# A change to a kernel

A Trainium2 kernel in Tile. Each change is traced through the code before it is run; then its result is given, and at the end why.

## The inputs

From the reference program:

~~~python
kernel_name = 'mk_adaln_d1_jaxref_r4_6d898b'
~~~

The reference program's inputs, by name, type and shape:

~~~text
L0_attn_x: float32 [2, 2048, 256]
L0_attn_qkv_w: float32 [768, 256]
L0_attn_qkv_b: float32 [768]
L0_attn_proj_w: float32 [256, 256]
L0_attn_proj_b: float32 [256]
L0_ffn_gate_w: float32 [8, 256]
L0_ffn_gate_b: float32 [8]
L0_ffn_expert_bias: float32 [8]
L0_ffn_w1: float32 [8, 256, 1024]
L0_ffn_b1: float32 [8, 1024]
L0_ffn_w2: float32 [8, 1024, 256]
L0_ffn_b2: float32 [8, 256]
L0_c: float32 [2, 256]
L0_wmod: float32 [256, 1536]
~~~

## The kernel

This version passes the check below.

~~~python
from contextlib import ExitStack
import numpy as np
import concourse.bass as bass
import concourse.tile as tile
from concourse import mybir
from concourse.bass import ds, ts
from concourse.masks import make_identity
from concourse._compat import with_exitstack
F32 = mybir.dt.float32
F32R = mybir.dt.float32r
I32 = mybir.dt.int32
AF = mybir.ActivationFunctionType
ALU = mybir.AluOpType
AX = mybir.AxisListType
NOSYNC = mybir.DependencyInfo(mybir.DependencyClass.NoSync, mybir.DependencyReason.DATA)
PSUM = bass.MemoryType.PSUM
DRAM = bass.MemoryType.DRAM
P = 128
B, N, C = 2, 2048, 256
H, D = 16, 16
NC2 = C // P
QB = 512
NQB = N // QB
TB = QB // P
NKT = N // P
NG = 4
KD = D + 1
KS = 3 * D
E, FF = 8, 1024
EP = 32
NF = FF // P
NTOK = B * N
NTT = NTOK // P
NEARLY = NTOK - 2 * QB
SOME = -(-(NEARLY // P - 2 * E + 1) // 2)
LEFT = (NTT + E - 1 - 2 * SOME) // 2
PAIRS = LEFT
SINGLES = (NTT + E - 1 - 2 * SOME + E) // 2 - LEFT
W1ROW = NC2 * FF + NF
W2ROW = NF * C + C
NOBODY = 2.0 * NTOK
EPS = 1e-5
SCALE = D**-0.5
SKEW = 5
FASTU = 29
LATE = 2
POOL_W1 = 0
POOL_W2 = 1
UPF = 4
POOL_H = 0
QUIET = 2
QUIET_TO = 13
WAIT = 4
LEAD = 18
@with_exitstack
def adaln_block_kernel(ctx: ExitStack, tc: tile.TileContext, d: dict, out: bass.AP):
    nc = tc.nc
    def dram(shape, name):
        return dpool.tile(shape, F32, tag=name, name=name)
    dpool = ctx.enter_context(tc.tile_pool(name="scratch", bufs=1, space=DRAM))
    kd = [dram([H, 2, D // 2, 2, N], f"kd{b}") for b in range(B)]
    qd = [dram([H, 2, D // 2, 2, N], f"qd{b}") for b in range(B)]
    vd = [dram([NG, P, NKT, 4 * KD], f"vd{b}") for b in range(B)]
    hx = [dram([n, 2 * C], f"hx{n}") for n in (NEARLY, NTOK)]
    perm = dram([E * NTOK + P, 1], "perm")
    const = ctx.enter_context(tc.tile_pool(name="const", bufs=1))
    def ctile(shape, name, dtype=F32, pool=const):
        return pool.tile(shape, dtype, tag=name, name=name)
    cT = ctile([P, NC2, B], "cT")
    nc.sync.dma_start(out=cT, in_=d["cT"])
    ident = ctile([P, P], "ident")
    make_identity(nc, ident)
    mhalf = ctile([P, TB], "mhalf")
    nc.gpsimd.memset(mhalf, -0.5)
    xsrc = d["x"].rearrange("(i t p) c -> i p t c", t=TB, p=P)
    mods = ctile([P, 2, NC2, B], "mods")
    sb_row = [ctile([P, C], f"sb{b}") for b in range(B)]
    cb_row = [ctile([P, C], f"cb{b}") for b in range(B)]
    gapb = [ctile([P, C], f"gapb{b}") for b in range(B)]
    gb0 = ctile([P, C], "gb0")
    gbd = ctile([P, C], "gbd")
    cum = ctile([P, E], "cum")
    nc.gpsimd.memset(cum, 0.0)
    gw = ctile([P, NC2, EP], "gw")
    gbias = ctile([P, 2, E], "gbias")
    ebase = ctile([P, E], "ebase")
    tri = ctile([P, P], "tri")
    ones = ctile([P, P], "ones")
    nc.gpsimd.memset(ones, 1.0)
    tokid = ctile([P, NTT], "tokid")
    rev = ctile([P, E], "rev")
    ap_ = ctx.enter_context(tc.tile_pool(name="attn_w", bufs=1))
    wk1 = ctx.enter_context(tc.tile_pool(name="work1", bufs=1))
    wk2 = ctx.enter_context(tc.tile_pool(name="work2", bufs=2))
    wk3 = ctx.enter_context(tc.tile_pool(name="work3", bufs=3))
    wk4 = ctx.enter_context(tc.tile_pool(name="work4", bufs=4))
    ptp = ctx.enter_context(tc.tile_pool(name="pt", bufs=8))
    ps_s = ctx.enter_context(tc.tile_pool(name="ps_s", bufs=3, space=PSUM))
    ps_m = ctx.enter_context(tc.tile_pool(name="ps_m", bufs=3, space=PSUM))
    ps_av = ctx.enter_context(tc.tile_pool(name="ps_av", bufs=1, space=PSUM))
    ps_w = ctx.enter_context(tc.tile_pool(name="ps_w", bufs=1, space=PSUM))
    prep = ExitStack()
    pr1 = prep.enter_context(tc.tile_pool(name="prep1", bufs=1))
    pr2 = prep.enter_context(tc.tile_pool(name="prep2", bufs=2))
    def atile(shape, name, dtype=F32):
        return ap_.tile(shape, dtype, tag=name, name=name)
    start_turn = [0]
    starting = ["wsmsmsm"]
    def wtile(name, shape=(P, QB)):
        if starting[0]:
            start_turn[0] += 1
            tag = starting[0][start_turn[0] % len(starting[0])]
            pool = {"w": ps_w, "s": ps_s, "m": ps_m}[tag]
        else:
            pool, tag = ps_w, "w"
        return pool.tile(list(shape), F32, tag=tag, name=name)
    av = ps_av.tile([P, QB], F32, tag="av", name="av")
    nc.vector.memset(av, 0.0)
    def ptile(shape, name, dtype=F32):
        return pr1.tile(shape, dtype, tag=name, name=name)
    wqk = [ptile([P, NC2, 4, P], f"wqk{i}", F32R) for i in range(2)]
    bqk = ptile([P, 4], "bqk")
    wv = [ptile([P, NC2, C], f"wv{i}", F32R) for i in range(2)]
    vtmp = ptile([P, NG, TB, 4, KD], "vtmp")
    pwg = [atile([P, NC2, C], f"pwg{b}") for b in range(B)]
    kst = [atile([P, 2, N], f"kst{i}", F32R) for i in range(2)]
    vst = [atile([P, NKT, 4, KD], f"vst{i}") for i in range(2)]
    qst = [atile([P, 2, 2, QB], f"qst{i}", F32R) for i in range(3)]
    nmx = atile([P, P], "nmx")
    for i in range(2):
        nc.vector.memset(qst[i].bitcast(F32), 0.0)
        nc.gpsimd.memset(kst[i].bitcast(F32), 1.0)
    wcol = wk1.tile([P, NC2, 2 * C], F32, tag="T", name="wcol")
    wsrc = d["wmod"].rearrange("(k p) m -> p k m", p=P)
    nc.scalar.dma_start(out=wcol, in_=wsrc[:, :, 0 : 2 * C])
    xin, css, exps, rotated = {}, {}, [], []
    def load_x(i, key, pool=wk3, tag="x"):
        xin[key] = pool.tile([P, TB, C], F32, tag=tag, name="x")
        one = nc.sync.dma_start(out=xin[key], in_=xsrc[i])
        if exps:
            tc.add_manual_dep(one.ins, exps[0].name, NOSYNC, reason="order")
    def load_cs(blk, to=None):
        if to is None:
            to = pr2.tile([P, 2, QB], F32, tag="cs", name="cs")
        css[blk] = to
        nc.sync.dma_start(out=css[blk], in_=d["cs"][:, :, ts(blk, QB)])
    load_x(0, ("x", 0))
    wqk32 = pr2.tile([P, NC2, 4, P], F32, tag="t0", name="wqk32")
    nc.scalar.dma_start(out=wqk32, in_=d["wqk"])
    load_cs(0)
    nc.sync.dma_start(out=bqk, in_=d["bqk"])
    load_x(1, ("x", 1))
    spare = wk1.tile([P, 2 * TB, C], F32, tag="dd", name="spare")
    wv32 = spare[:, 0:NC2]
    load_cs(1, spare[:, TB:].rearrange("p (r a) c -> p r (a c)", r=2))
    load_x(2, ("x", 2))
    load_cs(2)
    nc.sync.dma_start(out=wv32, in_=d["wv"])
    def split(dst, src, eng):
        nc.scalar.copy(dst[0], src)
        eng.tensor_tensor(dst[1], src, dst[0].bitcast(F32), ALU.subtract)
    sc = ctile([P, NC2, B], "sc")
    nc.scalar.activation(sc, cT, AF.Exp, scale=-1.0)
    nc.vector.tensor_scalar_add(sc, sc, 1.0)
    nc.vector.reciprocal(sc, sc)
    nc.vector.tensor_mul(sc, cT, sc)
    pm = wtile("pm", (P, 2, NC2, B))
    for i in range(2):
        for ch in range(NC2):
            for k in range(NC2):
                nc.tensor.matmul(
                    pm[:, i, ch, :], wcol[:, k, ds(i * C + ch * P, P)], sc[:, k, :],
                    start=(k == 0), stop=(k == NC2 - 1),
                )
    nc.vector.tensor_copy(mods[:, 0], pm[:, 0])
    nc.vector.tensor_scalar_add(mods[:, 1], pm[:, 1], 1.0)
    def mod_rows():
        wrow = wk1.tile([P, NC2, 4 * C], F32, tag="dd", name="wrow")
        nc.sync.dma_start(out=wrow, in_=wsrc[:, :, 2 * C :])
        pw = pr2.tile([P, NC2, C], F32, tag="hi", name="pw")
        nc.sync.dma_start(out=pw, in_=d["pw"])
        tmp = pr2.tile([P, 4, C], F32, tag="t0", name="tmp")
        tmp2 = pr2.tile([P, 2, C], F32, tag="t1", name="tmp2")
        pb = tmp[:, 3, :]
        nc.sync.dma_start(out=pb, in_=d["pb"].partition_broadcast(P))
        vbT = ptile([P, NC2], "vbT")
        nc.sync.dma_start(out=vbT, in_=d["vbT"])
        scb = wk1.tile([P, NC2, B, P], F32, tag="T", name="scb")
        nc.gpsimd.tensor_copy(scb, sc.unsqueeze(3).to_broadcast([P, NC2, B, P]))
        vbb = tmp2[:, 0, :].rearrange("p (k n) -> p k n", k=NC2)
        nc.gpsimd.tensor_copy(vbb, vbT.unsqueeze(2).to_broadcast([P, NC2, P]))
        for dst, name in ((gw, "gw"), (tri, "tri"), (tokid, "tokid")):
            nc.sync.dma_start(out=dst, in_=d[name])
        for dst, name in ((ebase, "ebase"), (rev, "rev")):
            nc.sync.dma_start(out=dst, in_=d[name].partition_broadcast(P))
        nc.sync.dma_start(out=gbias[:, 0, :], in_=d["gate_b"].partition_broadcast(P))
        nc.sync.dma_start(out=gbias[:, 1, :], in_=d["expert_bias"].partition_broadcast(P))
        yield
        for b in range(B):
            for kind in range(4):
                pg = wtile("pg", (P, C))
                for k in range(NC2):
                    nc.tensor.matmul(
                        pg, scb[:, k, b, :], wrow[:, k, ts(kind, C)],
                        start=(k == 0), stop=(k == NC2 - 1),
                    )
                if kind in (0, 3):
                    g = tmp[:, 0, :] if kind == 0 else (gb0, gbd)[b]
                    sgn = tmp[:, 1, :]
                    mag = tmp[:, 2, :]
                    nc.scalar.copy(g, pg)
                    nc.vector.tensor_scalar(sgn, g, 0.0, None, ALU.is_ge)
                    nc.gpsimd.tensor_scalar(sgn, sgn, 2.0, -1.0, ALU.mult, ALU.add)
                    nc.vector.scalar_tensor_tensor(mag, g, -1.0, g, ALU.mult, ALU.max)
                    nc.vector.scalar_tensor_tensor(g, mag, 0.25, sgn, ALU.max, ALU.mult)
                    if kind == 0:
                        nc.gpsimd.tensor_tensor(
                            pwg[b], pw, g.unsqueeze(1).to_broadcast([P, NC2, C]), ALU.mult
                        )
                        nc.gpsimd.tensor_tensor(gapb[b], pb, g, ALU.mult)
                        yield
                        pv = wtile("pv", (P, C))
                        for k in range(NC2):
                            nc.tensor.matmul(
                                pv, vbb[:, k, :], pwg[b][:, k, :],
                                start=(k == 0), stop=(k == NC2 - 1),
                            )
                        nc.vector.tensor_tensor(gapb[b], gapb[b], pv, ALU.add)
                elif kind == 1:
                    nc.scalar.copy(sb_row[b], pg)
                else:
                    nc.scalar.activation(cb_row[b], pg, AF.Identity, bias=1.0)
                yield
        nc.gpsimd.tensor_tensor(gbd, gbd, gb0, ALU.subtract)
        nobody = tmp2[:, 1, :]
        nc.gpsimd.memset(nobody, NOBODY)
        nc.sync.dma_start(
            out=perm[0 : E * NTOK, :].rearrange("(p r) o -> p (r o)", p=P), in_=nobody
        )
        nc.sync.dma_start(out=perm[E * NTOK :, :], in_=nobody[:, 0:1])
    scattered = {}
    def scatter(key, **args):
        one = nc.gpsimd.indirect_dma_start(**args).ins
        for other in scattered.setdefault(key, []):
            tc.declare_no_dep(one, other, reason="different rows")
        scattered[key].append(one)
    load_x(3, ("x", 3), wk1, "T")
    split(wqk, wqk32, nc.vector)
    def stats(src):
        st = wk2.tile([P, TB, 6], F32, tag="st", name="st")
        mv = wk2.tile([P, TB, 2], F32, tag="mv", name="mv")
        rstd = wk2.tile([P, TB], F32, tag="rstd", name="rstd")
        shift = wk2.tile([P, TB], F32, tag="shift", name="shift")
        for t in range(TB):
            nc.vector.bn_stats(st[:, t, :], src(t))
            nc.vector.bn_aggr(mv[:, t, :], st[:, t, :])
            yield
        nc.gpsimd.tensor_scalar(rstd, mv[:, :, 1], EPS, None, ALU.add)
        nc.gpsimd.tensor_tensor(rstd, rstd, mhalf, ALU.pow)
        nc.vector.scalar_tensor_tensor(
            shift, mv[:, :, 0], -1.0, rstd, ALU.mult, ALU.mult
        )
        yield
        return shift, rstd
    def hat(eng, dst, src, shift, rstd, t):
        if eng is nc.scalar:
            eng.activation(
                dst, src, AF.Identity, bias=shift[:, t : t + 1], scale=rstd[:, t : t + 1]
            )
        else:
            eng.tensor_scalar(
                dst, src, rstd[:, t : t + 1], shift[:, t : t + 1], ALU.mult, ALU.add
            )
    def layernorm1(b, key, h, engines, lo):
        x = xin.pop(key)
        shift, rstd = yield from stats(lambda t: x[:, t, :])
        for t in range(TB):
            hat(engines[t], x[:, t, :], x[:, t, :], shift, rstd, t)
            if t % 2:
                yield
        yield
        for ch in range(NC2):
            p = wtile("ln_t")
            for t in range(TB):
                nc.tensor.transpose(p[:, ts(t, P)], x[:, t, ts(ch, P)], ident)
            h32 = ptp.tile([P, QB], F32, tag="pt", name="h32")
            nc.scalar.activation(
                h32, p, AF.Identity,
                bias=mods[:, 0, ch, b : b + 1], scale=mods[:, 1, ch, b : b + 1],
            )
            split([part[:, ch, :] for part in h], h32, lo)
            yield
        yield
    PRODUCTS = [(l, m, k) for l, m in ((0, 0), (1, 0), (0, 1)) for k in range(NC2)]
    def rope(h, kind, blk, dst, eng):
        cs = css[blk]
        parts = []
        for eo in range(2):
            p = wtile("qk")
            for n, (l, m, k) in enumerate(PRODUCTS):
                nc.tensor.matmul(
                    p, wqk[l][:, k, 2 * kind + eo, :], h[m][:, k, :],
                    start=(n == 0), stop=(n == len(PRODUCTS) - 1),
                )
            t = pr2.tile([P, 2, QB], F32, tag=f"t{eo}", name="t")
            bias = bqk[:, 2 * kind + eo : 2 * kind + eo + 1]
            if eng is nc.vector:
                for trig in range(2):
                    eng.scalar_tensor_tensor(
                        t[:, trig, :], p, bias, cs[:, trig, :], ALU.add, ALU.mult
                    )
            else:
                nc.scalar.activation(t[:, 0, :], p, AF.Identity, bias=bias)
                for trig in (1, 0):
                    eng.tensor_tensor(t[:, trig, :], t[:, 0, :], cs[:, trig, :], ALU.mult)
            parts.append(t)
            yield
        r, o = parts
        eng.tensor_tensor(r[:, 0, :], r[:, 0, :], o[:, 1, :], ALU.subtract)
        rotated.append(eng.tensor_tensor(r[:, 1, :], r[:, 1, :], o[:, 0, :], ALU.add).ins)
        yield
        hi = pr2.tile([P, 2, QB], F32R, tag="hi", name="hi")
        nc.scalar.copy(hi, r)
        yield
        eng.tensor_tensor(r, r, hi.bitcast(F32), ALU.subtract)
        for l, part in enumerate((hi.bitcast(F32), r)):
            nc.sync.dma_start(out=dst[:, l, :, :, ts(blk, QB)], in_=part)
            yield
    def values(b, h, blk):
        for half in range(2):
            p = wtile("v", (P, 2, C))
            for t in range(2):
                for n, (l, m, k) in enumerate(PRODUCTS):
                    nc.tensor.matmul(
                        p[:, t, :], h[m][:, k, ts(2 * half + t, P)], wv[l][:, k, :],
                        start=(n == 0), stop=(n == len(PRODUCTS) - 1),
                    )
            for t in range(2):
                nc.scalar.copy(
                    vtmp[:, :, 2 * half + t, :, 0:D],
                    p[:, t, :].rearrange("p (g j d) -> p g j d", g=NG, j=4),
                )
            yield
        nc.sync.dma_start(
            out=vd[b][:, :, ts(blk, TB), :].rearrange("g p t c -> p g (t c)"),
            in_=vtmp.rearrange("p g t j d -> p g (t j d)"),
        )
        yield
    def load_k(b, g, cols=slice(0, N)):
        k = kst[(b * NG + g) % 2]
        for j in range(2):
            s = kd[b].rearrange("h l d e n -> h l (d e) n")[4 * g + j : 4 * g + 4 : 2, :, :, cols]
            for i, l in enumerate((0, 0, 1)):
                (nc.scalar if "m" in starting[0] and j else nc.sync).dma_start(
                    out=k[ds(64 * j + D * i, D), :, cols].bitcast(F32),
                    in_=s[:, l].rearrange("p e n -> e p n"),
                )
    def load_v(b, g, tiles=slice(0, NKT)):
        nc.sync.dma_start(
            out=vst[(b * NG + g) % 2].rearrange("p t j d -> p t (j d)")[:, tiles],
            in_=vd[b][g][:, tiles],
        )
    def load_q(u):
        b, g, qb = units[u]
        for j in range(2):
            s = qd[b].rearrange("h l d e n -> h l (d e) n")[
                4 * g + j : 4 * g + 4 : 2, :, :, ts(qb, QB)
            ]
            for i, l in enumerate((0, 1, 0)):
                (nc.scalar if "m" in starting[0] and j else nc.sync).dma_start(
                    out=qst[u % 3][ds(64 * j + D * i, D), j].bitcast(F32),
                    in_=s[:, l].rearrange("p e n -> e p n"),
                )
    units = [(b, g, qb) for b in range(B) for g in range(NG) for qb in range(NQB)]
    NU = len(units)
    mxs = {}
    before = []
    paced = {}
    DVE, ACT = nc.vector.engine, nc.scalar.engine
    def queue(one):
        if before:
            tc.add_manual_dep(one.ins, before[0].name, NOSYNC, reason="order")
        before[:] = [one.ins]
    HEADS = [(0, 0), (0, 1), (1, 0), (1, 1)]
    def max_mm(u, s, c):
        q, k = qst[u % 3], kst[u // NQB % 2]
        kc, qt = s // 4, s % 4
        p, j = HEADS[c]
        pm = ps_m.tile([P, QB], F32, tag="m", name="pm")
        one = nc.tensor.matmul(
            pm, q[0 : P - 1, j, p, ts(qt, P)], k[0 : P - 1, p, ts(kc, QB)],
            start=True, stop=True,
        )
        queue(one)
        paced[DVE] = nc.vector.tensor_reduce(
            mxs[u][:, 2 * j + p, qt, kc : kc + 1], pm, AX.X, ALU.max
        ).ins
    def gather_max(u):
        nc.vector.tensor_reduce(
            nmx[:, 0:16].unsqueeze(2), mxs.pop(u).rearrange("p c t k -> p (c t) k"),
            AX.X, ALU.max, negate=True,
        )
    def set_shift(u):
        p = wtile("mt", (P, P))
        nc.tensor.transpose(p, nmx, ident)
        nt = wk2.tile([16, P], F32R, tag="nt", name="nt")
        nc.vector.tensor_copy(nt, p[0:16, :])
        nc.sync.dma_start(
            out=qst[u % 3][P - 1 : P]
            .bitcast(F32)
            .rearrange("o j p (t n) -> o (j p t) n", n=P),
            in_=nt.bitcast(F32),
        )
    def score(T, c):
        u, i = divmod(T, NKT)
        q, k = qst[u % 3], kst[u // NQB % 2]
        p, j = HEADS[c]
        pool, tag = (ps_m, "m") if c == 3 and T >= NU * NKT - LEAD + LATE else (ps_s, "s")
        s = pool.tile([P, QB], F32, tag=tag, name="s")
        one = nc.tensor.matmul(
            s, k[:, p, ts(i, P)], q[:, j, p, :], start=True, stop=True
        )
        queue(one)
        pt = ptp.tile([P, QB], F32, tag="pt", name="pt")
        one = nc.scalar.activation(pt, s, AF.Exp, scale=SCALE)
        paced[ACT] = one.ins
        if not exps:
            exps.append(one.ins)
        return pt
    def weigh(u, i, pts):
        v = vst[u // NQB % 2]
        for c in (1, 2, 3, 0):
            one = nc.tensor.matmul(
                av[ds(c * 32, KD), :], v[:, i, c, :], pts[c],
                start=(i == 0), stop=(i == NKT - 1),
            )
            queue(one)
    atts = {}
    def normalize(u, ot):
        b, g, qb = units[u]
        if g == 0:
            atts[b, qb] = wk4.tile([P, TB, C], F32, tag="att", name="att")
        yield
        p = wtile("ot_t", (P, TB, P))
        for t in range(TB):
            nc.tensor.transpose(p[:, t, :], ot[:, ts(t, P)], ident)
        pv = p.rearrange("p t (j r) -> p t j r", j=4)
        rec = wk2.tile([P, TB, 4], F32, tag="rec", name="rec")
        nc.vector.reciprocal(rec, pv[:, :, :, D])
        nc.vector.tensor_tensor(
            atts[b, qb][:, :, ts(g, 4 * D)].rearrange("p t (j d) -> p t j d", j=4),
            pv[:, :, :, 0:D],
            rec.unsqueeze(3).to_broadcast([P, TB, 4, D]),
            ALU.mult,
        )
        yield
    def transposed(src, copy):
        T = wk1.tile([P, NC2, QB], F32, tag="T", name="T")
        for ch in range(NC2):
            p = wtile("T_t")
            for t in range(TB):
                nc.tensor.transpose(p[:, ts(t, P)], src(t)[:, ts(ch, P)], ident)
            copy(T[:, ch, :], p)
            yield
        return T
    def finish_block(b, qb, fast):
        i = b * NQB + qb
        small = nc.vector if fast else nc.gpsimd
        load_x(i, ("r", i))
        yield
        xg = xin.pop(("r", i))
        gp = gapb[b].unsqueeze(1).to_broadcast([P, TB, C])
        nc.gpsimd.tensor_tensor(xg, xg, gp, ALU.add)
        att = atts.pop((b, qb))
        aT = yield from transposed(lambda t: att[:, t, :], nc.scalar.copy)
        dd = wk1.tile([P, TB, 2 * C], F32, tag="dd", name="dd")
        for half in range(2):
            p = wtile("po", (P, 2, C))
            for t in range(2):
                for k in range(NC2):
                    nc.tensor.matmul(
                        p[:, t, :], aT[:, k, ts(2 * half + t, P)], pwg[b][:, k, :],
                        start=(k == 0), stop=(k == NC2 - 1),
                    )
            nc.vector.tensor_tensor(
                dd[:, ts(half, 2), C:], p, xg[:, ts(half, 2), :], ALU.add
            )
            yield
        shift, rstd = yield from stats(lambda t: dd[:, t, C:])
        h2 = dd[:, :, 0:C]
        for t in range(TB):
            hat(small, h2[:, t, :], dd[:, t, C:], shift, rstd, t)
            if t % 2:
                yield
        small.tensor_tensor(h2, h2, cb_row[b].unsqueeze(1).to_broadcast([P, TB, C]), ALU.mult)
        yield
        small.tensor_tensor(h2, h2, sb_row[b].unsqueeze(1).to_broadcast([P, TB, C]), ALU.add)
        yield
        yield
        for rows in hx:
            if (i + 1) * QB <= rows.shape[0]:
                nc.sync.dma_start(
                    out=rows[ts(i, QB), :].rearrange("(t p) c -> p t c", p=P), in_=dd
                )
        hT = yield from transposed(lambda t: h2[:, t, :], nc.scalar.copy)
        shape = [P, TB, E]
        p = wtile("gate", (P, P))
        for k in range(NC2):
            for t in range(TB):
                nc.tensor.matmul(
                    p[ds(t * EP, EP), :], gw[:, k, :], hT[:, k, ts(t, P)],
                    start=(k == 0), stop=(k == NC2 - 1),
                )
        gT = wk1.tile([P, P], F32, tag="T", name="gT")
        nc.scalar.copy(gT, p)
        yield
        p = wtile("gate_t", (P, TB, EP))
        nc.tensor.transpose(p.rearrange("p t e -> p (t e)"), gT, ident)
        lg = wk2.tile(shape, F32, tag="lg", name="lg")
        mask = wk2.tile(shape, F32, tag="mask", name="mask")
        best = wk2.tile([P, TB], F32, tag="best", name="best")
        bb = best.unsqueeze(2).to_broadcast(shape)
        for k in range(2):
            nc.vector.tensor_tensor(
                lg, lg if k else p[:, :, 0:E], gbias[:, k, :].unsqueeze(1).to_broadcast(shape), ALU.add
            )
        nc.vector.tensor_reduce(best, lg, AX.X, ALU.max)
        nc.vector.tensor_tensor(lg, lg, bb, ALU.is_equal)
        nc.vector.tensor_tensor(lg, lg, rev.unsqueeze(1).to_broadcast(shape), ALU.mult)
        nc.vector.tensor_reduce(best, lg, AX.X, ALU.max)
        nc.vector.tensor_tensor(mask, lg, bb, ALU.is_equal)
        cm = wk2.tile(shape, F32, tag="cm", name="cm")
        small.tensor_copy(cm[:, 0, :], cum)
        for t in range(TB):
            small.tensor_tensor(
                cm[:, t + 1, :] if t + 1 < TB else cum, cm[:, t, :], mask[:, t, :], ALU.add
            )
        yield
        p = wtile("rank", shape)
        nc.tensor.matmul(
            p.rearrange("p t e -> p (t e)"), tri, mask.rearrange("p t e -> p (t e)"),
            start=True, stop=False,
        )
        nc.tensor.matmul(
            p.rearrange("p t e -> p (t e)"), ones, cm.rearrange("p t e -> p (t e)"),
            start=False, stop=True,
        )
        nc.vector.tensor_tensor(lg, p, ebase.unsqueeze(1).to_broadcast(shape), ALU.add)
        nc.vector.tensor_tensor(lg, lg, mask, ALU.mult)
        nc.vector.tensor_reduce(best, lg, AX.X, ALU.add)
        row = wk2.tile([P, TB], I32, tag="row", name="row")
        nc.vector.tensor_copy(row, best)
        yield
        for t in range(TB):
            scatter(
                "perm", out=perm[:, :],
                out_offset=bass.IndirectOffsetOnAxis(ap=row[:, t : t + 1], axis=0),
                in_=tokid[:, i * TB + t : i * TB + t + 1], in_offset=None,
            )
        yield
    moe = {}
    def open_moe():
        prep.close()
        for name, bufs in (("m1", 1), ("m2", 2), ("m4", 4), ("m7", 7)):
            moe[name] = ctx.enter_context(tc.tile_pool(name=name, bufs=bufs))
        for name, n in (
            ("some", NTT), ("all", NTT), ("odd", NTT // 2), ("slot", NTT), ("enum", 2 * E)
        ):
            moe[name] = mtile([P, n], name)
            nc.sync.dma_start(out=moe[name], in_=d[name].partition_broadcast(P))
        moe["upto"] = mtile([P, 2 * E, 2 * E], "upto")
        nc.sync.dma_start(
            out=moe["upto"].rearrange("p e f -> p (e f)"), in_=d["upto"].partition_broadcast(P)
        )
        moe["part"] = mtile([P, 1], "part")
        nc.sync.dma_start(out=moe["part"], in_=d["part"])
    def mtile(shape, name, dtype=F32):
        return moe["m1"].tile(shape, dtype, tag=name, name=name)
    def tables(pairs, singles, lim, rows):
        ng, ns = pairs + singles, 2 * pairs + singles
        tt, red = nc.vector.tensor_tensor, nc.vector.tensor_reduce
        K = E if lim == "some" else 2 * E
        space = wk1.tile([P, NC2 * QB], F32, tag="T", name="space")
        used = [0]
        def room(shape):
            n = int(np.prod(shape[1:]))
            part = space[:, ds(used[0], n)]
            used[0] += n
            return part if len(shape) == 2 else part.rearrange("p (a b) -> p a b", b=shape[2])
        big = room([P, 2 * E * NTT])
        def summed(shape, vec, by, op, to):
            n = shape[1] * shape[2]
            part = big[:, 0:n].rearrange("p (a b) -> p a b", b=shape[2])
            tt(part, vec, by, op)
            red(to, part, AX.X, ALU.add)
        def over(vec, n):
            return vec.unsqueeze(2).to_broadcast([P, vec.shape[1], n])
        def under(vec, n):
            return vec.unsqueeze(1).to_broadcast([P, n, vec.shape[1]])
        p = wtile("cnt", (P, E))
        nc.tensor.matmul(p, ones, cum, start=True, stop=True)
        cnt, left = room([P, E]), room([P, E])
        nc.vector.tensor_copy(cnt, p)
        summed([P, E, NTT], over(cnt, NTT), under(moe[lim], E), ALU.is_gt, left)
        if "taken" not in moe:
            moe["taken"] = mtile([P, E], "taken")
            nc.vector.memset(moe["taken"], 0.0)
        taken = moe["taken"]
        tt(left, left, taken, ALU.subtract)
        yield
        number, end, base, where = (room([P, K]) for _ in range(4))
        half = number[:, 0:E]
        summed([P, E, NTT // 2], over(left, NTT // 2), under(moe["odd"], E), ALU.is_gt, half)
        nc.vector.tensor_copy(where[:, 0:E], taken)
        if K > E:
            nc.vector.scalar_tensor_tensor(number[:, E:], half, -2.0, left, ALU.mult, ALU.add)
            nc.vector.scalar_tensor_tensor(where[:, E:], half, 2.0, taken, ALU.mult, ALU.add)
        summed([P, K, K], under(number, K), moe["upto"][:, 0:K, 0:K], ALU.mult, end)
        tt(base, end, number, ALU.subtract)
        enum, slot = moe["enum"][:, 0:K], moe["slot"][:, 0:ng]
        nc.vector.scalar_tensor_tensor(where, enum, float(NTT), where, ALU.mult, ALU.add)
        nc.vector.scalar_tensor_tensor(where, base, -2.0, where, ALU.mult, ALU.add)
        yield
        oh = room([P, ng, K])
        ge = big[:, 0 : ng * K].rearrange("p (a b) -> p a b", b=K)
        tt(oh, over(slot, K), under(base, ng), ALU.is_ge)
        tt(ge, over(slot, K), under(end, ng), ALU.is_ge)
        tt(oh, oh, ge, ALU.subtract)
        first, row, te = room([P, ng]), room([P, ns]), room([P, ng])
        summed([P, ng, K], oh, under(where, ng), ALU.mult, first)
        nc.vector.scalar_tensor_tensor(first, slot, 2.0, first, ALU.mult, ALU.add)
        tiles = row[:, 0 : 2 * pairs].rearrange("p (n g) -> p n g", g=2)
        nc.vector.tensor_copy(tiles[:, :, 0], first[:, 0:pairs])
        nc.vector.tensor_scalar(tiles[:, :, 1], first[:, 0:pairs], 1.0, None, ALU.add)
        if singles:
            nc.vector.tensor_copy(row[:, 2 * pairs :], first[:, pairs:])
        tt(row, row, ident[:, 0:ns], ALU.mult)
        rowp = room([P, 1])
        red(rowp, row, AX.X, ALU.add)
        irow = mtile([P, 1], "irow", I32)
        nc.vector.tensor_copy(irow, rowp)
        who = mtile([P, P], "who")
        read = nc.gpsimd.indirect_dma_start(
            out=who, out_offset=None, in_=perm.rearrange("(r p) o -> r (p o)", p=P),
            in_offset=bass.IndirectOffsetOnAxis(ap=irow, axis=0),
        ).ins
        summed([P, ng, K], oh, under(enum, ng), ALU.mult, te)
        iw = mtile([P, ng], f"iw{lim}", I32)
        nc.vector.tensor_scalar(iw, te, float(P), moe["part"], ALU.mult, ALU.add)
        if lim == "some":
            for bound in (end, base):
                nc.vector.tensor_scalar(bound, bound, float(ng), None, ALU.min)
            tt(base, end, base, ALU.subtract)
            nc.vector.scalar_tensor_tensor(taken, base, 2.0, taken, ALU.mult, ALU.add)
        else:
            empty = room([P, ng])
            red(empty, oh, AX.X, ALU.add)
            nc.vector.tensor_scalar(empty, empty, -NOBODY, NOBODY, ALU.mult, ALU.add)
        yield
        p = wtile("who_p", (P, P))
        nc.tensor.transpose(p, who, ident)
        tok = room([P, ns])
        nc.vector.tensor_copy(tok, p[:, 0:ns])
        if lim == "all":
            tiles = tok[:, 0 : 2 * pairs].rearrange("p (n g) -> p n g", g=2)
            tt(tiles, tiles, over(empty[:, 0:pairs], 2), ALU.add)
            tt(tok[:, 2 * pairs :], tok[:, 2 * pairs :], empty[:, pairs:], ALU.add)
        iin = mtile([P, ns], f"iin{lim}", I32)
        nc.vector.tensor_scalar(iin, tok, float(NTOK - 1), None, ALU.min)
        iout = mtile([P, ns], f"iout{lim}", I32)
        nc.vector.tensor_copy(iout, tok)
        in_b1 = mtile([P, ns], f"in_b1{lim}")
        nc.vector.tensor_scalar(in_b1, tok, float(N), None, ALU.is_ge)
        yield
        for i in range(ng):
            cols = range(2 * i, 2 * i + 2) if i < pairs else range(pairs + i, pairs + i + 1)
            groups.append((iw[:, i : i + 1], cols, iin, iout, in_b1, rows, read))
    outd = out.rearrange("b n c -> (b n) c")
    groups = []
    w1s, w2s, xs, xTs, hhs, w1p, w2p = {}, {}, {}, {}, {}, {}, {}
    def fetch(s):
        iw, cols, iin, _, _, rows, read = groups[s]
        xs[s] = []
        for i in cols:
            xs[s].append(moe["m7"].tile([P, 2 * C], F32, tag="xr", name="xr"))
            last = nc.gpsimd.indirect_dma_start(
                out=xs[s][-1], out_offset=None, in_=rows[:, :],
                in_offset=bass.IndirectOffsetOnAxis(ap=iin[:, i : i + 1], axis=0),
            ).ins
        w1s[s] = moe["m2"].tile([P, W1ROW], F32, tag="ew1", name="ew1")
        w2s[s] = moe["m2"].tile([P, W2ROW], F32, tag="ew2", name="ew2")
        for w, src, other in (
            (w1s[s], d["ew1"], read), (w2s[s], d["ew2"], last)
        ):
            with tc.issue_after(last if s else other):
                nc.gpsimd.indirect_dma_start(
                    out=w, out_offset=None, in_=src,
                    in_offset=bass.IndirectOffsetOnAxis(ap=iw, axis=0),
                )
    spare_w2 = [qst[i].rearrange("p j i q -> p (j i q)") for i in (2, 0)]
    def exact(s):
        return UPF if s and len(groups[s][1]) == 2 else 0
    def low(eng, dst, src, high):
        eng.tensor_tensor(dst, src, high.bitcast(F32), ALU.subtract)
    def split_w1(s):
        n = exact(s)
        if not n:
            return
        parts = [
            kst[1][:, i, ds(s % 2 * N // 2, NC2 * n * P)].rearrange("p (k m) -> p k m", k=NC2)
            for i in range(2)
        ]
        w = w1s[s][:, 0 : NC2 * FF].rearrange("p (k m) -> p k m", k=NC2)[:, :, FF - n * P :]
        for k in range(NC2):
            nc.scalar.copy(parts[0][:, k], w[:, k])
            low(nc.gpsimd if k < POOL_W1 else nc.vector, parts[1][:, k], w[:, k], parts[0][:, k])
        w1p[s] = parts
    def split_w2(s):
        w, wh = w2s[s], spare_w2[s % 2]
        wl = []
        for i in range(NF * C // QB):
            part = ts(i, QB)
            nc.scalar.copy(wh[:, part], w[:, part])
            wl.append(ptp.tile([P, QB], F32R, tag="pt", name="wl"))
            low(nc.gpsimd if i < POOL_W2 else nc.vector, wl[i], w[:, part], wh[:, part])
        w2p[s] = wh, wl
    def turn(s):
        g = len(xs[s])
        p = ps_s.tile([P, NC2, g, P], F32, tag="s", name="xT_p")
        for h in range(g):
            for k in range(NC2):
                nc.tensor.transpose(p[:, k, h, :], xs[s][h][:, ts(k, P)], ident)
        p = p.rearrange("p k g n -> p k (g n)")
        n = exact(s)
        parts = [qst[1][:, s % 2, i, :].rearrange("p (k m) -> p k m", k=NC2) for i in range(2)]
        xT = None
        if n < NF:
            xT = moe["m2"].tile([P, NC2, g * P], F32, tag="xT", name="xT")
            nc.vector.tensor_copy(xT, p)
        if n:
            nc.scalar.copy(parts[0], p)
            low(nc.vector, parts[1], xT if n < NF else p, parts[0])
        xTs[s] = xT, parts
    def up(s):
        g, w, (xT, (xh, xl)) = len(xs[s]), w1s.pop(s), xTs.pop(s)
        n = exact(s)
        wh, wl = w1p.pop(s, (None, None))
        hh = kst[0][:, s % 2, 0 : NF * g * P].rearrange("p (f n) -> p f n", f=NF)
        hl = [wk4.tile([P, NF // 2, g * P], F32R, tag="att", name="hlow") for _ in range(2)]
        hhs[s] = hh, hl
        per = QB // (g * P)
        for f0 in range(0, NF, per):
            p = ps_m.tile([P, per, g * P], F32, tag="m", name="ph")
            for i in range(per):
                f = f0 + i
                terms = []
                for k in range(NC2):
                    if f < NF - n:
                        terms.append((w[:, ds(k * FF + f * P, P)], xT[:, k, :]))
                    else:
                        at = ts(f - NF + n, P)
                        for one, two in ((wh, xh), (wh, xl), (wl, xh)):
                            terms.append((one[:, k, at], two[:, k, :]))
                for t, (one, two) in enumerate(terms):
                    nc.tensor.matmul(
                        p[:, i, :], one, two, start=(t == 0), stop=(t == len(terms) - 1)
                    )
            hid = moe["m4"].tile([P, per, g * P], F32, tag="hid", name="hid")
            for i in range(per):
                bias = w[:, NC2 * FF + f0 + i : NC2 * FF + f0 + i + 1]
                nc.scalar.activation(hid[:, i, :], p[:, i, :], AF.Relu, bias=bias)
            high = hh[:, f0 : f0 + per]
            nc.scalar.copy(high, hid)
            low(nc.gpsimd if f0 < POOL_H else nc.vector, hl[f0 // 4][:, f0 % 4 : f0 % 4 + per], hid, high)
    def down(s):
        _, cols, _, iout, in_b1, _, _ = groups[s]
        wh, wl = w2p.pop(s)
        hh, hl = hhs.pop(s)
        w = w2s.pop(s)
        ps = [ps_s.tile([P, C], F32, tag="s", name="py") for _ in cols]
        for f in range(NF):
            w_hi, w_lo = wh[:, ts(f, C)], wl[f // 2][:, ts(f % 2, C)]
            for h, p in enumerate(ps):
                n = ts(h, P)
                hi, lo = hh[:, f, n], hl[f // 4][:, f % 4, n]
                for i, (one, two) in enumerate(((hi, w_hi), (hi, w_lo), (lo, w_hi))):
                    nc.tensor.matmul(
                        p, one, two, start=(f == 0 and i == 0), stop=(f == NF - 1 and i == 2)
                    )
        for p, i, xr in zip(ps, cols, xs.pop(s)):
            gb = moe["m1"].tile([P, C], F32, tag="gb", name="gb")
            nc.vector.scalar_tensor_tensor(
                gb, gbd, in_b1[:, i : i + 1], gb0, ALU.mult, ALU.add
            )
            y = moe["m2"].tile([P, C], F32, tag="yo", name="yo")
            nc.vector.tensor_tensor(y, p, w[:, ds(NF * C, C)], ALU.add)
            nc.vector.tensor_tensor(y, y, gb, ALU.mult)
            nc.vector.tensor_tensor(y, y, xr[:, C:], ALU.add)
            scatter(
                "out", out=outd,
                out_offset=bass.IndirectOffsetOnAxis(ap=iout[:, i : i + 1], axis=0),
                in_=y, in_offset=None, bounds_check=NTOK - 1, oob_is_err=False,
            )
    def experts():
        n = SOME + PAIRS + SINGLES
        fetch(0)
        fetch(1)
        yield
        turn(0)
        yield
        up(0)
        split_w2(0)
        split_w1(1)
        s = 0
        while s < n:
            yield
            if s + 1 < n:
                turn(s + 1)
            while len(groups) < min(s + 3, n):
                yield
            if s + 2 < n:
                fetch(s + 2)
            yield
            if s + 1 < n:
                up(s + 1)
                split_w2(s + 1)
            yield
            down(s)
            if s + 2 < n:
                split_w1(s + 2)
            s += 1
    def run(gen):
        for _ in gen:
            pass
    def skewed(gens, by):
        live, turn = [], 0
        gens = list(gens)
        while gens or live:
            if gens and turn % by == 0:
                live.append(gens.pop(0))
            turn += 1
            live = [g for g in live if next(g, run) is not run]
    h0 = {}
    def split_h(pool=pr2, tags=("hh", "hl")):
        return [pool.tile([P, NC2, QB], F32R, tag=t, name="h") for t in tags]
    def first(blk):
        h0[blk] = split_h() if blk < 2 else split_h(wk4, ("att", "att"))
        yield from layernorm1(0, ("x", blk), h0[blk], (nc.scalar,) * TB, nc.vector if blk < 2 else nc.gpsimd)
        yield from rope(h0[blk], 1, blk, kd[0], nc.vector if blk < 3 else nc.gpsimd)
        load_k(0, 0, slice(blk * QB, (blk + 1) * QB))
        if blk == 0:
            yield from rope(h0[blk], 0, blk, qd[0], nc.vector)
            load_q(blk)
        if blk == 0:
            load_cs(3)
    skewed([first(blk) for blk in range(NQB)], SKEW)
    split(wv, wv32, nc.gpsimd)
    def after_start(one):
        tc.add_manual_dep(one.ins, rotated[-1].name, NOSYNC, reason="order")
    after_start(nc.gpsimd.memset(vtmp[:, :, :, :, D:KD].rearrange("p g t j o -> p (g t) (j o)"), 1.0))
    after_start(nc.gpsimd.memset(nmx, 0.0))
    after_start(nc.gpsimd.memset(qst[2].bitcast(F32), 0.0))
    def rest_of_first():
        yield from rope(h0[1], 0, 1, qd[0], nc.gpsimd)
        load_q(1)
        for blk in range(NQB):
            yield from values(0, h0[blk], blk)
            load_v(0, 0, ts(blk, TB))
        for blk in range(2, NQB):
            yield
            yield from rope(h0[blk], 0, blk, qd[0], nc.gpsimd)
            if blk == 2:
                load_q(blk)
        yield from mod_rows()
    def second(blk):
        i = NQB + blk
        load_x(i, ("x", i))
        load_cs(blk)
        yield
        yield
        h = split_h()
        yield from layernorm1(1, ("x", i), h, (nc.gpsimd,) * TB, nc.gpsimd)
        yield from rope(h, 1, blk, kd[1], nc.gpsimd)
        yield from rope(h, 0, blk, qd[1], nc.gpsimd)
        yield from values(1, h, blk)
    todo = [rest_of_first()] + [second(blk) for blk in range(NQB)]
    run_norm, urgent, later = [], [], []
    def advance(queue, k=1):
        with ExitStack() as behind:
            for ins in paced.values() if queue is todo else ():
                behind.enter_context(tc.issue_after(ins))
            while queue and k:
                if next(queue[0], run) is run:
                    queue.pop(0)
                else:
                    k -= 1
    def first_experts():
        for _ in range(WAIT):
            yield
        yield from tables(SOME, 0, "some", hx[0])
        later.append(experts())
        advance(later)
    starting[0] = "wsss"
    last = None
    for T in range(-LEAD, NU * NKT):
        u, i = divmod(T, NKT)
        if T == 0:
            starting[0] = ""
        mu, ms = divmod(T + LEAD, NKT)
        if mu < NU and ms == 0:
            mxs[mu] = wk2.tile([P, 4, TB, 4], F32, tag="mx", name="mx")
        if T >= 0 and i == 1:
            if 3 <= u + 2 < NU:
                load_q(u + 2)
            if u % NQB == 0 and u + NQB < NU:
                load_k(*units[u + NQB][:2])
        if T >= 0 and i == 2 and u % NQB == 0 and u + NQB < NU:
            load_v(*units[u + NQB][:2])
        if ms == 0 and 0 < mu <= NU:
            set_shift(mu - 1)
        pts = []
        for c in range(4):
            if T >= 0:
                pts.append(score(T, c))
            if mu < NU:
                max_mm(mu, ms, c)
        if mu < NU and ms == NKT - 1:
            gather_max(mu)
        if last is not None:
            weigh(*last)
            lu, li, _ = last
            if li == NKT - 1:
                ot = wk1.tile([P, QB], F32, tag="ot", name="ot")
                nc.scalar.copy(ot, av)
                run_norm.append(normalize(lu, ot))
                b, g, qb = units[lu]
                if g == NG - 1:
                    urgent.append(finish_block(b, qb, u == NU - 1))
                    if (b * NQB + qb + 1) * QB == NEARLY:
                        urgent.append(first_experts())
        last = (u, i, pts) if T >= 0 else None
        if T >= 0:
            advance(run_norm, 2)
            if not 0 <= QUIET_TO - i < QUIET:
                advance(urgent, 1 if u < FASTU else 2)
        advance(todo)
        if not todo and not moe:
            open_moe()
    weigh(*last)
    ot = wk1.tile([P, QB], F32, tag="ot", name="ot")
    nc.scalar.copy(ot, av)
    run(normalize(NU - 1, ot))
    urgent.append(finish_block(B - 1, NQB - 1, True))
    urgent.append(tables(PAIRS, SINGLES, "all", hx[1]))
    while urgent:
        advance(urgent, 2)
        advance(later)
    while later:
        advance(later)
def _rope_tables():
    pos = np.arange(N, dtype=np.float32)
    inv = np.float32(1.0) / np.float32(10000.0) ** (
        np.arange(0, D, 2, dtype=np.float32) / np.float32(D)
    )
    freqs = (pos[None, :] * inv.astype(np.float32)[:, None]).astype(np.float32)
    cs = np.stack([np.cos(freqs), np.sin(freqs)], axis=1)
    return np.tile(cs, (H, 1, 1))
def kernel(**inputs):
    import concourse.bacc as _bacc
    import concourse.tile as _tile
    from concourse.bass_utils import run_bass_kernel_spmd as _run
    a = {k.removeprefix("L0_"): np.asarray(v) for k, v in inputs.items()}
    wqk, bqk = [], []
    for i in range(2):
        w = a["attn_qkv_w"][i * C : (i + 1) * C].reshape(H, D, C)
        bias = a["attn_qkv_b"][i * C : (i + 1) * C].reshape(H, D)
        for eo in range(2):
            wqk.append(w[:, eo::2].reshape(P, C))
            bqk.append(bias[:, eo::2].reshape(P))
    wqk = np.stack(wqk).transpose(2, 0, 1).reshape(NC2, P, 4, P).transpose(1, 0, 2, 3)
    def chunked(w):
        return w.reshape(NC2, P, -1).transpose(1, 0, 2)
    ew1 = np.concatenate(
        [
            a["ffn_w1"].reshape(E, NC2, P, FF).transpose(0, 2, 1, 3).reshape(E, P, NC2 * FF),
            a["ffn_b1"].reshape(E, NF, P).transpose(0, 2, 1),
        ],
        axis=2,
    ).reshape(E * P, W1ROW)
    ew2 = np.concatenate(
        [
            a["ffn_w2"].reshape(E, NF, P, C).transpose(0, 2, 1, 3).reshape(E, P, NF * C),
            np.broadcast_to(a["ffn_b2"][:, None, :], (E, P, C)),
        ],
        axis=2,
    ).reshape(E * P, W2ROW)
    f32 = np.float32
    arrays = {
        "x": a["attn_x"].reshape(NTOK, C),
        "wqk": wqk,
        "bqk": np.stack(bqk, axis=1),
        "wv": chunked(a["attn_qkv_w"][2 * C :].T),
        "vbT": a["attn_qkv_b"][2 * C :].reshape(NC2, P).T,
        "pw": chunked(a["attn_proj_w"].T),
        "pb": a["attn_proj_b"],
        "cs": _rope_tables(),
        "cT": a["c"].T.reshape(NC2, P, B).transpose(1, 0, 2),
        "wmod": a["wmod"],
        "gw": np.pad(chunked(a["ffn_gate_w"].T), ((0, 0), (0, 0), (0, EP - E))),
        "gate_b": a["ffn_gate_b"],
        "expert_bias": a["ffn_expert_bias"],
        "ew1": ew1,
        "ew2": ew2,
        "tri": np.triu(np.ones((P, P), f32), 1),
        "tokid": np.arange(NTOK, dtype=f32).reshape(NTT, P).T,
        "ebase": np.arange(E, dtype=f32) * NTOK,
        "rev": E - np.arange(E, dtype=f32),
        "enum": np.tile(np.arange(E, dtype=f32), 2),
        "slot": np.arange(NTT, dtype=f32),
        "all": np.arange(NTT, dtype=f32) * P,
        "some": np.arange(NTT, dtype=f32) * P + P - 1,
        "odd": np.arange(NTT // 2, dtype=f32) * 2 + 1,
        "upto": np.tril(np.ones((2 * E, 2 * E), f32)).reshape(4 * E * E),
        "part": np.arange(P, dtype=f32).reshape(P, 1),
    }
    nc = _bacc.Bacc("TRN2", target_bir_lowering=False, num_devices=1)
    sent, d = {}, {}
    for name, v in arrays.items():
        sent[f"in_{name}"] = v = np.ascontiguousarray(v)
        d[name] = nc.dram_tensor(
            f"in_{name}", v.shape, mybir.dt.from_np(v.dtype), kind="ExternalInput"
        ).ap()
    out = nc.dram_tensor("out_x", (B, N, C), F32, kind="ExternalOutput").ap()
    with _tile.TileContext(nc, schedule_with_timeline_sim=True) as tc:
        adaln_block_kernel(tc, d, out)
    r = _run(nc, [sent], core_ids=[0])
    return r.results[0]["out_x"]
~~~

## The check

Each version is built for the chip and then run in the instruction-level simulator with its race detector on. The run must end, and the outputs must be finite and agree with the reference within bounds. A version can fail by a data race, a semaphore race, a deadlock, NaN or inf, wrong values, a read of memory that it has not written, or a refusal by the build. The simulator fills memory that was never written with NaN and refuses most reads of bytes that still belong to an earlier tile. Tile gives a tile its slot at its first write; tiles of one tag take their slots in the order in which the code first writes them, while other ready work may be reordered; a deadlock over slots is found when the kernel is built.

## Change 1, to the kernel above

~~~diff
--- before.py
+++ after.py
@@ -31,7 +31,7 @@
 NF = FF // P
 NTOK = B * N
 NTT = NTOK // P
-NEARLY = NTOK - 2 * QB
+NEARLY = NTOK - QB
 SOME = -(-(NEARLY // P - 2 * E + 1) // 2)
 LEFT = (NTT + E - 1 - 2 * SOME) // 2
 PAIRS = LEFT
@@ -47,6 +47,7 @@
 POOL_W1 = 0
 POOL_W2 = 1
 UPF = 4
+LAST_U = 4
 POOL_H = 0
 QUIET = 2
 QUIET_TO = 13
@@ -371,8 +372,17 @@
                     out=qst[u % 3][ds(64 * j + D * i, D), j].bitcast(F32),
                     in_=s[:, l].rearrange("p e n -> e p n"),
                 )
-    units = [(b, g, qb) for b in range(B) for g in range(NG) for qb in range(NQB)]
+    units = []
+    for last in (
+        ((2, 0), (2, 1), (3, 0), (2, 2), (3, 1), (2, 3), (3, 2), (3, 3)),
+        ((2, 0), (2, 1), (3, 0), (3, 1), (2, 2), (3, 2), (2, 3), (3, 3)),
+    ):
+        b = len(units) // (NG * NQB)
+        units += [(b, g, qb) for g in range(NG - 2) for qb in range(NQB)]
+        units += [(b, g, qb) for g, qb in last]
     NU = len(units)
+    whole = [b * NG + g for b, g, _ in units]
+    loads = {NU - whole[::-1].index(G): divmod(G + 2, NG) for G in range(B * NG - 2)}
     mxs = {}
     before = []
     paced = {}
@@ -383,7 +393,7 @@
         before[:] = [one.ins]
     HEADS = [(0, 0), (0, 1), (1, 0), (1, 1)]
     def max_mm(u, s, c):
-        q, k = qst[u % 3], kst[u // NQB % 2]
+        q, k = qst[u % 3], kst[whole[u] % 2]
         kc, qt = s // 4, s % 4
         p, j = HEADS[c]
         pm = ps_m.tile([P, QB], F32, tag="m", name="pm")
@@ -413,7 +423,7 @@
         )
     def score(T, c):
         u, i = divmod(T, NKT)
-        q, k = qst[u % 3], kst[u // NQB % 2]
+        q, k = qst[u % 3], kst[whole[u] % 2]
         p, j = HEADS[c]
         pool, tag = (ps_m, "m") if c == 3 and T >= NU * NKT - LEAD + LATE else (ps_s, "s")
         s = pool.tile([P, QB], F32, tag=tag, name="s")
@@ -428,7 +438,7 @@
             exps.append(one.ins)
         return pt
     def weigh(u, i, pts):
-        v = vst[u // NQB % 2]
+        v = vst[whole[u] % 2]
         for c in (1, 2, 3, 0):
             one = nc.tensor.matmul(
                 av[ds(c * 32, KD), :], v[:, i, c, :], pts[c],
@@ -912,10 +922,10 @@
         if T >= 0 and i == 1:
             if 3 <= u + 2 < NU:
                 load_q(u + 2)
-            if u % NQB == 0 and u + NQB < NU:
-                load_k(*units[u + NQB][:2])
-        if T >= 0 and i == 2 and u % NQB == 0 and u + NQB < NU:
-            load_v(*units[u + NQB][:2])
+            if u in loads:
+                load_k(*loads[u])
+        if T >= 0 and i == 2 and u in loads:
+            load_v(*loads[u])
         if ms == 0 and 0 < mu <= NU:
             set_shift(mu - 1)
         pts = []
@@ -953,7 +963,7 @@
     urgent.append(finish_block(B - 1, NQB - 1, True))
     urgent.append(tables(PAIRS, SINGLES, "all", hx[1]))
     while urgent:
-        advance(urgent, 2)
+        advance(urgent, LAST_U)
         advance(later)
     while later:
         advance(later)
~~~

### Trace

1. Hunks in order.
 - NEARLY goes from NTOK - 2*QB to NTOK - QB. This changes the shape of hx[0], SOME/PAIRS, and the block that triggers `first_experts`.
 - `LAST_U = 4` is new, used in the tail loop.
 - `units` is reordered so groups 2 and 3 interleave. `whole` and `loads` are new.
 - `max_mm`, `score` and `weigh` pick kst/vst by `whole[u] % 2`.
 - In the main loop, `load_k`/`load_v` fire on `u in loads` instead of `u % NQB == 0`.
 - The tail advances `urgent` by 4 instead of 2.

2. Constants. NEARLY = 4096 - 512 = 3584, which is 28 tiles. SOME = ceil((28 - 16 + 1)/2) = 7. LEFT = (32 + 7 - 14)//2 = 12, so PAIRS = 12. SINGLES = (25 + 8)//2 - 12 = 4. Are 7 full pairs always available? Full tiles number at least ceil((3584 - 8*127)/128) = 21, and pairs at least (21 - 8)/2 = 6.5, so 7. The guarantee holds. Groups total 7 + 12 + 4 = 23; the old constants gave 5 + 14 + 4 = 23.

3. Room in `space`, 1024 floats. For "all": ng = 16, ns = 28, K = 16. The sum is big 512, cnt and left 16, four of 16 = 64, oh 256, first 16, row 28, te 16, rowp 1, empty 16, tok 28, giving 953. It fits. For "some": ng = 7, ns = 14, K = 8, far below. `big` needs at most 512 in any `summed`, and ng*K is 256. This closes.

4. Trigger. `(b * NQB + qb + 1) * QB == NEARLY` gives 7*512 for b = 1, qb = 2. `finish_block` is appended only for g = 3. In the second list g = 3 occurs with qb 0, 1, 2, 3 in that order, so blocks 4, 5, 6 stand in `urgent` ahead of `first_experts`. hx[0] has 3584 rows, and the test `(i + 1) * QB <= rows.shape[0]` admits i = 0..6, so all its rows are written. This closes.

5. Unit order by hand. b = 0: units 0-3 are (0, qb), 4-7 are (1, qb), 8 (2,0), 9 (2,1), 10 (3,0), 11 (2,2), 12 (3,1), 13 (2,3), 14 (3,2), 15 (3,3). b = 1: 16-19 group 0, 20-23 group 1, then 24 (2,0), 25 (2,1), 26 (3,0), 27 (3,1), 28 (2,2), 29 (3,2), 30 (2,3), 31 (3,3). Each (b, g, qb) occurs once, so NU = 32. `whole` is 0 for units 0-3, 1 for 4-7, 2 or 3 for 8-15, 4 for 16-19, 5 for 20-23, and 6 or 7 after that. The last unit is still (1,3,3), as the tail's `finish_block(B - 1, NQB - 1, True)` expects. The loop variable `last` is reset by `last = None` before the main loop.

6. `loads` by hand. The key is NU minus the reversed index of G, which is the last position of G plus one.
 - G = 0: last position 3, key 4, value divmod(2, 4) = (0, 2).
 - G = 1: last 7, key 8, value (0, 3).
 - G = 2: last 13, key 14, value (1, 0).
 - G = 3: last 15, key 16, value (1, 1).
 - G = 4: last 19, key 20, value (1, 2).
 - G = 5: last 23, key 24, value (1, 3).
 Each load writes the parity buffer that its G has just released. For example key 8 puts (0,3) in kst[1], and its first use in `max_mm` is unit 10 at T = 160 - 18 = 142, after T = 129. Key 14 loads (1,0) at T = 225, ahead of unit 16's maxima at T = 238. Code order is right for these six.

7. The eight values of `whole` need eight loads. Six are in `loads`, for wholes 2 to 7. Whole 0 is loaded by `load_k(0, 0, slice(blk * QB, (blk + 1) * QB))` in `first` and `load_v(0, 0, ts(blk, TB))` in `rest_of_first`. Who loads whole 1, that is (0, 1)? In the old code at u = 0 the test `u % NQB == 0 and u + NQB < NU` held, so `load_k(*units[4][:2])` and `load_v(*units[4][:2])` fetched (0, 1). In the new code `0 in loads` is False, as the smallest key is 4. No other call of `load_k` or `load_v` is printed. So (0, 1) is never loaded.

8. What do units 4-7 read? `max_mm` and `score` take kst[1], which holds the start-up `nc.gpsimd.memset(kst[i].bitcast(F32), 1.0)` for i = 1. Those bytes are written and finite, though they are not the keys. `weigh` takes `v = vst[whole[u] % 2]` = vst[1] and runs `nc.tensor.matmul(av[...], v[:, i, c, :], pts[c], ...)`.

9. Is vst[1] written earlier under any name? The memsets cover av, qst[0..2], kst[0..1], cum, ones, mhalf, nmx and columns of vtmp, never vst. `load_v(0, 0, ...)` goes to vst[(0*4 + 0) % 2] = vst[0]. The first write of vst[1] is key 8's `load_v(0, 3)` at T = 8*16 + 2 = 130. The first read is the weigh of unit 4, tile 0, issued at T = 65. The read precedes every write by 65 trips in code, and Tile gives the tile its slot only at that later write. A dependency tracker sees no producer for this read.

10. Remaining places. Does the reorder upset the att slots? Att(1, 0) is first written at the normalize of unit 16, about T = 273. `finish_block(0, 0)` is queued once unit 10 ends, at T = 176, and its att reads lie within its first few yields. The tiles are taken qb 0..3 and finished in that order, so this gives no cycle. `LAST_U` alters only how many generator steps are coded between steps of `later`; `experts` waits on `len(groups)` by yielding, so it stays in step.

11. Weighing. The scheduling constants and the other loads hold up. The missing load of (0, 1) is certain on every schedule. It would leave wrong values through kst[1], but the first illegal act is the read of vst[1] by the AV matmuls of unit 4, before anything has written that tile. The simulator's NaN fill would carry it into av, att and everything downstream if the read were let through. The forecast is a failure by a read of never-written memory, with NaN as the nearest alternative label.

Verdict before the run: it reads memory that it has not written, or goes out of bounds (chance of passing: 3 in 100).

### Result

The version read memory that it had not written, or went out of bounds.

~~~text
RuntimeError: Attempt to read data for sbuf tensor vst1_146 (id: 37) accessed memory that's uninitialized
~~~

## Trying a fix

Steps 7 to 9 found this fault. The message's vst1_146 is vst[1], which `weigh` reads for units 4-7 before any `load_v` fills it. The repair must restore the (0, 1) load at u = 0; one entry in `loads` serves kst[1] and vst[1] alike.

~~~diff
--- before.py
+++ after.py
@@ -384,4 +384,5 @@
     whole = [b * NG + g for b, g, _ in units]
     loads = {NU - whole[::-1].index(G): divmod(G + 2, NG) for G in range(B * NG - 2)}
+    loads[0] = (0, 1)
     mxs = {}
     before = []
~~~

Key 0 issues `load_k(0, 1)` at T = 1 and `load_v(0, 1)` at T = 2, ahead of unit 4's maxima at T = 46 and its first weigh at T = 65. Eight wholes then have eight loads, and no space is added. The remaining risk is a fault that the early stop hid, in the earlier finish of blocks or the tail with `LAST_U`; the hand counts show the modulation rows and the second batch coded well before unit 10 ends, so a pass is likely. Chance of passing: 89 in 100.

The patched version passed the check.

The run confirms that the reordered units, the new constants and `LAST_U` pass together once pair (0, 1) is loaded; none was tested alone, and the patched version was not run on a chip. The patch cures the fault: it supplies missing data, adds no order beyond what the loads need, and gives up no part of the change. By the code, separate `u == 0` cases that call `load_k(0, 1)` and `load_v(0, 1)` would serve as well; that was not run. The hand counts that the try names are not printed above. Counted by the yields in the code, the modulation rows are coded by T = 25 and the second batch by T = 137, while unit 10 ends at T = 176.

## Why change 1 failed

The deciding rule is that the bytes of a tile that a matmul reads must be written before the read, and it comes from the check. Before the change the old periodic test also held at the first unit, so the same test that refilled a released buffer made the first load of the odd one.

By the code a chip would be harmed too: group 1 of batch 0 would be computed with keys of 1.0 and whatever bytes the value tile held. That was not run.

The trace in hindsight. The forecast of the trace was right. Step 7 decided it by matching loads to groups, and step 9 placed the read ahead of the write; both hold. Step 9's list of memsets leaves out `nobody` and `moe["taken"]`; neither writes vst, so its conclusion stands. Step 10 argues the att slots only briefly, and leaves out the `hlow` tiles that share the tag; the patched version passed with the same unit order, which settles that doubt for the simulator. The wrong scores of step 8 are absent from the patched version, since the added entry calls `load_k` as well.

To carry over. When a periodic prefetch test is replaced by a table of trigger points, list every group that is consumed and match each to a load, the first trip included, because the old test at trip 0 may have fetched a group that the new range leaves out.
